# A change to a kernel

A Trainium2 kernel in raw Bass. Each change is traced through the code before it is run; then its result is given, and at the end why.

## The inputs

From the reference program:

~~~python
kernel_name = 'mk_early_fusion_d1_tok_img512_r4_073b1d'
~~~

The reference program's inputs, by name, type and shape:

~~~text
x: float32 [16, 3, 176, 208]
txt: float32 [16, 128, 128]
L0_tok_W: float32 [128, 768]
L0_tok_b: float32 [128]
L0_tok_cls_token: float32 [1, 1, 128]
L0_tok_pos_emb: float32 [1, 144, 1]
L0_attn_in_w: float32 [512, 128]
L0_attn_in_b: float32 [512]
L0_attn_conv_w: float32 [256, 1, 4]
L0_attn_conv_b: float32 [256]
L0_attn_xp_w: float32 [288, 256]
L0_attn_xp_b: float32 [288]
L0_attn_dt_w: float32 [256, 256]
L0_attn_dt_b: float32 [256]
L0_attn_A_log: float32 [256, 16]
L0_attn_D_skip: float32 [256]
L0_attn_out_w: float32 [128, 256]
L0_attn_out_b: float32 [128]
L0_attn_ln_g: float32 [128]
L0_attn_ln_b: float32 [128]
L0_ffn_Wr: float32 [128, 8]
L0_ffn_W1: float32 [8, 128, 512]
L0_ffn_b1: float32 [8, 512]
L0_ffn_W2: float32 [8, 512, 128]
L0_ffn_b2: float32 [8, 128]
~~~

## The kernel

This version passes the check below. Parts that the changes do not touch are left out, as marked.

~~~python
from contextlib import ExitStack
import concourse.bass as bass
from concourse import mybir
ALU = mybir.AluOpType
ACT = mybir.ActivationFunctionType
AX = mybir.AxisListType
F32 = mybir.dt.float32
BF16 = mybir.dt.bfloat16
I32 = mybir.dt.int32
P = 128
B = 16
NPATCH = 143
TI = NPATCH + 1
T = TI + 128
KT = 6
NH = 2
NS = 16
KC = 4
E = 8
FT = 4
# ... lines 21 to 24 left out
NG = B * T // UNIT
TILES = E * CAP // P
AHEAD = 3
ROW = P + E
SETS = 6
# ... lines 30 to 35 stand in the diff
NSTEP = NBITS // 2
S_GONE = -104.0
HEAD = 17
REST = T - HEAD
SEG = REST + 1
# ... lines 41 to 43 left out
V_INB, V_CB, V_DTIN, V_DTB, V_D, V_OUTB, V_LNG, V_LNB, V_EPS, V_LE, V_B1 = 0, 4, 6, 8, 10, 12, 13, 14, 15, 16, 17
NV = V_B1 + E * FT
def each_batch(eng, body):
    body(0, 0, True)
    body(1, 1, True)
    with eng.Fori(1, B // 2) as i:
        for s in range(2):
            body(i * 2 + s, s, False)
def pipelined(eng, *steps):
    lag = max(g for _, g in steps)
    start = lag + 2 + lag % 2
    def turn(i):
        for body, g in steps:
            if 0 <= i - g < B:
                body(i - g, (i - g) % 2)
    for i in range(start):
        turn(i)
    with eng.Fori(start // 2, B // 2) as k:
        for p in range(2):
            for body, g in steps:
                body(k * 2 + (p - g), (p - g) % 2)
    for i in range(B, B + lag):
        turn(i)
def freed(eng, sem, b, back, per=1):
    if not isinstance(b, int):
        eng.wait_ge(sem, b * per + (1 - back) * per)
    elif b >= back:
        eng.wait_ge(sem, min(b + 1 - back, B) * per)
def nothing(*_):
    pass
def build_program(nc, patches, txt, tokw, tok_rows, tok_cols, vecs, inw, convw, xpw, xprow, xpb, dtw, alog, outw, wr,
# ... lines 75 to 79 left out
    dt_tab = [nc.dram_tensor(f"dt_tab{g}", [P * NH, 2, QUAD, REST], F32, kind="Internal").ap()
              for g in range(B // QUAD)]
    carry_tab = nc.dram_tensor("carry_tab", [P * PAIRS, CARRY], F32, kind="Internal").ap()
    with ExitStack() as ctx:
        def sb(name, shape, dt=F32):
            return ctx.enter_context(nc.sbuf_tensor(name, shape, dt))
        def sem(name):
            return ctx.enter_context(nc.semaphore(name))
        psum = ctx.enter_context(nc.psum_tensor("psum", [P, 8 * 512], F32))
        bank = [psum[:, i * 512:(i + 1) * 512] for i in range(8)]
        WORK = 15232
        first = sb("first", [P, 2 * KT * TI + KT * P + 2 * NH * T])
        work = sb("work", [P, WORK])
        xn = sb("xn", [P, B, T])
        xs = sb("xs", [P, B, NH, T])
        dt = sb("dt", [P, B, NH, T])
        dtx = sb("dtx", [P, B, NH, T])
        vec = sb("vec", [P, NV])
        nvec = sb("nvec", [P, 2 * NH])
        ident = sb("ident", [P, P])
        tri = sb("tri", [P, P])
        meanm = sb("meanm", [P, P])
# ... lines 102 to 107 stand in the diff
        xprow_s = sb("xprow_s", [P, NH, NH * P])
        wdt = sb("wdt", [P, NH, NH * P])
        dt_bias = sb("dt_bias", [P, NH])
        dtw_s = sb("dtw_s", [P, NH, NH * P])
        outw_s = sb("outw_s", [P, NH, P])
        convw_s = sb("convw_s", [P, NH * KC])
        negA = sb("negA", [P, NH, NS])
        wr_s = sb("wr_s", [P, E])
        group = sb("group", [P, P])
        below = sb("below", [P, P])
        steps = sb("steps", [P, NSTEP, WAYS - 1], I32)
        lowx = sb("lowx", [P, P], BF16)
        def view(arr, off, *shape, rows=P, dtype=F32):
# ... lines 121 to 123 left out
            v = arr[0:rows, off:off + (size if dtype != BF16 else size // 2)]
            if dtype != F32:
                v = v.bitcast(dtype)
# ... lines 127 to 131 left out
        class Scratch:
            def __init__(self, off=B * T):
                self.off = off
            def take(self, *shape, **kw):
                size = 1
                for d in shape:
                    size *= d
                v = view(work, self.off, *shape, **kw)
                self.off += size if kw.get("dtype") != BF16 else size // 2
                assert self.off <= WORK, self.off
                return v
            def two(self, *shape, **kw):
                return [self.take(*shape, **kw) for _ in range(2)]
        def row(arr, b):
            return arr[:, bass.ds(b, 1), :].rearrange("p o t -> p (o t)")
        def both(arr, b):
            return arr[:, bass.ds(b, 1), :, :].rearrange("p o h t -> p (o h) t")
        stage_done = [sem(f"stage{k}_done") for k in range(3)]
# ... lines 150 to 152 left out
        passed = sem("passed")
        def apart(eng):
            eng.sem_inc(passed, 1)
        block = ctx.enter_context(nc.Block())
        class Norm:
            def __init__(self, name, src, dst, src_ok, m):
                self.src, self.dst, self.src_ok, self.turn = src, dst, src_ok, (self, 1)
                self.mean, self.cent, self.sq, self.var, self.log, self.rstd, self.out = (
                    sem(f"{name}_{n}") for n in ("mean", "cent", "sq", "var", "log", "rstd", "out"))
# ... lines 162 to 172 left out
            def act_square(self, b, s):
# ... lines 174 to 176 left out
                act.activation(self.sqb[s], row(self.dst, b), ACT.Square).then_inc(self.sq, 1)
            def act_rstd(self, b, s):
                act = nc.scalar
                act.wait_ge(self.var, b + 1)
                act.activation(self.logb[s], bank[6][:, 0:T], ACT.Ln, bias=vec[:, V_EPS:V_EPS + 1]).then_inc(
# ... lines 182 to 184 left out
                act.activation(self.rsb[s], self.logb[s], ACT.Exp, scale=-0.5).then_inc(self.rstd, 1)
            def dve_center(self, b, s):
# ... lines 187 to 190 left out
            def dve_scale(self, b, s):
# ... lines 192 to 194 left out
        (consts_in, late_in, tok_mm, tok_ev, in_mm, in_ev, conv_tap, conv_ok, c_exp, c_log, c_sig, x_ok, pads_ok,
         nvec_ok, negA_exp, negA_ok, h_saved) = (
            sem(n) for n in ("consts_in", "late_in", "tok_mm", "tok_ev", "in_mm", "in_ev", "conv_tap", "conv_ok",
                             "c_exp", "c_log", "c_sig", "x_ok", "pads_ok", "nvec_ok", "negA_exp", "negA_ok",
                             "h_saved"))
        batch_in = [sem(f"batch_in{s}") for s in range(2)]
# ... lines 201 to 203 left out
        dlog = [view(first, 2 * KT * TI + KT * P + i * NH * T, NH, T) for i in range(2)]
        tokr_s = m.take(P, rows=3)
        tokc_s = m.take(TI, rows=3)
        xpad = m.two(NH, T + KC - 1)
        norm_in = Norm("norm_in", hT, xn, tok_ev, m)
        EARLY = [(vec[:, :], vecs), (tokw_s, tokw), (tokr_s, tok_rows), (tokc_s, tok_cols), (meanm[:, :], mean_c),
                 (inw_s[:, :], inw), (convw_s[:, :], convw)]
        LATE = [(ident[:, :], ident_c), (xpw_s[:, :, :], xpw), (xprow_s[:, :, :], xprow), (xpb_s[:, :], xpb),
                (dtw_s[:, :, :], dtw), (negA[:, :, :], alog), (outw_s[:, :, :], outw), (wr_s[:, :], wr),
# ... lines 213 to 225 stand in the diff
                pe.wait_ge(late_in, 16 * len(LATE))
                for a in range(NH):
                    for k in range(NH):
                        mm = nc.tensor.matmul(bank[(4, 7)[a]][:, 0:NH * P], xprow_s[:, k, a * P:(a + 1) * P],
                                              dtw_s[:, k, :], start=(k == 0), stop=(k == NH - 1))
                    mm.then_inc(w_mm, 1)
                for h in range(NH):
                    for k in range(NH):
                        mm = nc.tensor.matmul(bank[1][:, h:h + 1], dtw_s[:, k, h * P:(h + 1) * P],
# ... lines 235 to 241 stand in the diff
                for k in range(NH):
                    mm = nc.tensor.matmul(bank[1][0:32, 0:T], xpw_s[:, k, :], both(xs, b)[:, k, :],
                                          start=(k == 0), stop=(k == NH - 1))
                mm.then_inc(xp_mm, 1)
            def steps(b, s):
                if isinstance(b, int) and b == 0:
                    setup()
                pe.wait_ge(x_ok, b + 1)
                freed(pe, dt_relu, b, 1, NH)
                for h in range(NH):
                    for k in range(NH):
                        mm = nc.tensor.matmul(bank[(4, 7)[h]][:, 0:T], wdt[:, k, h * P:(h + 1) * P],
                                              both(xs, b)[:, k, :], start=(k == 0), stop=(k == NH - 1))
                mm.then_inc(dt_mm, 1)
            return steps, rows
        def steps_act(act):
            def setup(b, s):
                if not (isinstance(b, int) and b == 0):
                    return
                act.wait_ge(late_in, 16 * len(LATE))
                nc.scalar.activation(negA[:, :, :], negA[:, :, :], ACT.Exp).then_inc(negA_exp, 1)
# ... lines 263 to 269 stand in the diff
                apart(act)
                for h in range(NH):
                    a = nc.scalar.activation(both(dt, b)[:, h, :], bank[(4, 7)[h]][:, 0:T], ACT.Abs,
                                             bias=dt_bias[:, h:h + 1])
                a.then_inc(dt_abs, 1)
            def sp_e(b, s):
                act.wait_ge(dt_abs, b + 1)
                apart(act)
                nc.scalar.activation(both(dt, b), both(dt, b), ACT.Exp, scale=-1.0).then_inc(dt_exp, 1)
            def sp_l(b, s):
                act.wait_ge(dt_exp, b + 1)
                freed(act, dt_ok, b, 2)
                apart(act)
                nc.scalar.activation(dlog[s], both(dt, b), ACT.Ln, bias=1.0).then_inc(dt_log, 1)
            def rows(b, s):
                act.wait_ge(xp_mm, b + 1)
                if not (isinstance(b, int) and b < 2):
# ... lines 287 to 298 stand in the diff
                    return
                nc.vector.memset(xhalf[:, :], 1.0).then_inc(xph_ok, 1)
# ... lines 301 to 306 stand in the diff
                nc.vector.tensor_tensor(dt_bias[:, :], bank[1][:, 0:NH], vec[:, V_DTB:V_DTB + NH],
                                        ALU.add).then_inc(bias_ok, 1)
                dve.wait_ge(negA_exp, 1)
                nc.vector.tensor_scalar(negA[:, :, :], negA[:, :, :], -1.0, None, ALU.mult).then_inc(negA_ok, 1)
            def relu(b, s):
                dve.wait_ge(dt_abs, b + 1)
                freed(dve, dt_ok, b, 2)
# ... lines 314 to 334 stand in the diff
                apart(dve)
                nc.vector.tensor_tensor(both(dt, b), dlog[s], drel[s], ALU.add).then_inc(dt_ok, 1)
            def times_x(b, s):
# ... lines 338 to 344 stand in the diff
                if b >= 2:
                    sp.wait_ge(tok_mm, b - 1)
                sp.dma_start(pat[s], patches[b]).then_inc(batch_in[s], 16)
                sp.dma_start(hT[:, b, TI:T], txt[:, b, :]).then_inc(batch_in[s], 16)
            def keep_rows(b):
                s, g, j = b % 2, b // QUAD, b % QUAD
                sp.wait_ge(bcf_ev, b + 1)
                sp.dma_start(bc_head[:, b, :], bcf[s][:, 0:HEAD]).then_inc(bc_kept[s], 16)
                for a in range(2):
                    sp.dma_start(bc_tab[g][:, a, j, :], bcf[s][a * NS:(a + 1) * NS, HEAD:T]).then_inc(bc_kept[s], 16)
            def keep_dt(b):
                g, j = b // QUAD, b % QUAD
                sp.wait_ge(dtx_ok, b + 1)
                for a, arr in enumerate((dt, dtx)):
                    sp.dma_start(dt_tab[g].rearrange("(p h) a j t -> p h a j t", h=NH)[:, :, a, j, :],
                                 arr[:, b, :, HEAD:T]).then_inc(dt_kept, 16)
# ... lines 361 to 370 left out
        def start_pe(pe):
            pe.wait_ge(consts_in, 16 * len(EARLY))
            def tok(b, s):
# ... lines 374 to 376 left out
                for k in range(KT):
                    mm = nc.tensor.matmul(bank[0][:, 0:TI], tokw_s[:, k, :], pat[s][:, k, :], start=False,
                                          stop=(k == KT - 1))
                mm.then_inc(tok_mm, 1)
            def inproj(b, s):
                pe.wait_ge(norm_in.out, b + 1)
                freed(pe, in_ev, b, 1)
                for h in range(NH):
                    mm = nc.tensor.matmul(bank[2 + h][:, 0:T],
                                          inw_s[:, h * P:(h + 1) * P], row(xn, b), start=True, stop=True)
                mm.then_inc(in_mm, 1)
            steps, rows = steps_pe(pe)
            pipelined(pe, (norm_in.pe_mean, 1), (tok, 0), (inproj, 3), (norm_in.pe_var, 1), (steps, 6), (rows, 6))
        def start_act(act):
# ... lines 391 to 395 left out
            def evict(b, s):
                act.wait_ge(tok_mm, b + 1)
                nc.scalar.copy(row(hT, b)[:, 0:TI], bank[0][:, 0:TI]).then_inc(tok_ev, 1)
            def pad(b, s):
                act.wait_ge(in_mm, b + 1)
                freed(act, conv_ok, b, 2)
                for h in range(NH):
# ... lines 403 to 408 stand in the diff
                nc.scalar.activation(both(dtx, b), both(xs, b), ACT.Exp, scale=-1.0).then_inc(c_exp, 1)
            def c_l(b, s):
                act.wait_ge(c_exp, b + 1)
                apart(act)
                nc.scalar.activation(both(dtx, b), both(dtx, b), ACT.Ln, bias=1.0).then_inc(c_log, 1)
            def c_s(b, s):
# ... lines 415 to 424 stand in the diff
            dve.wait_ge(consts_in, 16 * len(EARLY))
            nc.vector.tensor_scalar(nvec[:, :], vec[:, V_INB:V_INB + 2 * NH], -1.0, None, ALU.mult).then_inc(nvec_ok, 1)
# ... lines 427 to 450 stand in the diff
        m = Scratch(0)
        s_rowB, s_rowC = m.two(PAIRS // 2 * B * HEAD)
        s_mask = m.take(QUAD * SEG)
# ... lines 454 to 459 stand in the diff
        at += PAIRS * CARRY
        s_max, s_live, s_ones, s_cnt = (view(first, at + i * PAIRS, PAIRS) for i in range(4))
        at += 4 * PAIRS
        s_tab = view(first, at, PAIRS + 3)
        at += PAIRS + 3
# ... lines 465 to 469 left out
        s_idx = view(first, at + 16, 4, dtype=I32)
        s_jI = view(first, at + 20, 4, dtype=I32)
        at += 24
        live = view(first, at, PAIRS, rows=1, dtype=I32)
# ... lines 474 to 478 left out
        S = {n: sem(f"scan_{n}") for n in ("clip", "src", "out", "logsum", "inp", "state", "decay", "gate", "ltail",
                                           "htail", "wpad", "ysum", "added", "picked")}
        rows_in = [sem(f"scan_rows{i}") for i in range(5)]
        first_in = [sem(f"scan_first{g}") for g in range(B // QUAD)]
        packed = [sem(f"scan_packed{g}") for g in range(B // QUAD)]
        (s_set, s_masked, s_apad, s_flag, s_flagged, s_base, s_list, s_listed, s_tabbed, s_mine_in, s_skip) = (
            sem(n) for n in ("scan_set", "scan_mask", "scan_apad", "scan_flag", "scan_flagged", "scan_base", "scan_list",
# ... lines 486 to 490 left out
        def until(eng, name, value):
            if not isinstance(value, int) or value > 0:
                eng.wait_ge(S[name], value)
        class Head:
            def __init__(self, n):
                self.k = self.n = n
                self.w, self.L = n % 4, n % 2
                self.clips, self.used = 2 * n + 2, n + 1
            def flat(self, buf):
                return buf[:, 0:B * NH * HEAD]
            body = flat
            def decays(self, buf):
                return self.flat(buf).rearrange("p (s t) -> p s t", t=HEAD)[:, :, 1:]
            def half(self, buf, q):
                n = B * NH * HEAD // 2
                return buf[:, q * n:(q + 1) * n]
            def log_half(self, buf, h):
                return self.flat(buf).rearrange("p (b h t) -> p b h t", h=NH, t=HEAD)[:, :, h, :]
            def both(self, arr):
                return arr[:, :, :, 0:HEAD]
            def tokens(self, arr, q):
                return arr[:, q * (B // 2):(q + 1) * (B // 2), :, 0:HEAD]
            def row(self, rows):
                return rows[:, self.n * B * HEAD:(self.n + 1) * B * HEAD].rearrange(
                    "p (b o t) -> p b o t", b=B, o=1).to_broadcast([P, B, NH, HEAD])
            def tail(self, a):
                return s_carry[:, self.n, :, a * B:(a + 1) * B].rearrange("p h b -> p b h")
            def last(self, buf):
                return self.flat(buf).rearrange("p (b h t) -> p b h t", h=NH, t=HEAD)[:, :, :, HEAD - 1]
        class Rest:
            def flat(self, buf):
                return buf
            def seg(self, buf):
                return buf.rearrange("p (s t) -> p s t", t=SEG)
            def body(self, buf):
                return self.seg(buf)[:, :, 1:]
            decays = body
            def pads(self, buf):
                return self.seg(buf)[:, :, 0]
        class First(Rest):
# ... lines 531 to 534 left out
                self.clips, self.chunk, self.used = clips + 3, chunk, chunk + 16
            def row(self, rows):
                g, j = self.i // 2, self.i % 2
                at = g // 2 * (NS // 2 * B * HEAD) + (g % 2 * 2 + j) * 2 * REST
                return rows[:, at:at + 2 * REST].rearrange("p (b o t) -> p b o t", b=2, o=1).to_broadcast(
                    [P, 2, NH, REST])
            def both(self, arr):
                return arr[:, 2 * self.i:2 * self.i + 2, :, HEAD:]
            def by_half(self, buf):
                return buf.rearrange("p (b h t) -> p b h t", h=NH, t=SEG)
            def log_half(self, buf, h):
                return self.by_half(buf)[:, :, h, 1:]
            def tail(self, a):
                return s_carry[:, 0, :, a * B + 2 * self.i:a * B + 2 * self.i + 2].rearrange("p h b -> p b h")
            def pads(self, buf):
                return self.by_half(buf)[:, :, :, 0]
        class Pack(Rest):
# ... lines 552 to 556 left out
            def part(self, arr, a):
                return arr[:, self.region * QUAD:(self.region + 1) * QUAD, :, :].rearrange("p b h t -> p (b h t)")[
                    :, a * QUAD * REST:(a + 1) * QUAD * REST].rearrange("p (b t) -> p b t", b=QUAD)
            def sums(self, h, q):
                return bank[(4 if h and self.last else 6) + q][:, 0:2 * REST]
# ... lines 562 to 588 left out
        def scan_sync(sp):
# ... lines 590 to 608 left out
            sp.wait_ge(s_set, 6)
# ... lines 610 to 615 left out
        def scan_pe(pe):
# ... lines 617 to 620 left out
                nc.tensor.matmul(bank[7][:, L_ALL:L_ALL + 1], meanm[:, :], s_tab[:, PAIRS - 1:PAIRS], start=True,
                                 stop=True).then_inc(s_base, 1)
            def listed(value):
                pe.wait_ge(s_list, value)
                nc.tensor.matmul(bank[7][:, L_LIST:L_LIST + PAIRS + 3], s_hot, s_tab, start=True,
# ... lines 626 to 634 stand in the diff
                                          start=False, stop=(x.k == NS - 1))
                mm.then_inc(S["ysum"], 1)
            def add_first(x):
                for q in range(2):
# ... lines 639 to 646 stand in the diff
                                     x.body(s_w[x.w])[:, q * NH:(q + 1) * NH, :], start=False,
                                     stop=True).then_inc(S["ysum"], 1)
            def add_pack(x):
                def before(h, q):
                    if x.last and h:
                        until(pe, "added", x.chunk - 2)
                        until(pe, "decay", x.k + 1)
                    else:
                        until(pe, "added", x.chunk + (2 * h + q - 1))
                    b = x.g * QUAD + 2 * q
                    nc.tensor.matmul(x.sums(h, q), ident[:, :], xs[:, b:b + 2, h, HEAD:], start=True,
                                     stop=False)
                def add(h, q):
                    nc.tensor.matmul(x.sums(h, q), s_sel[h],
                                     x.body(s_w[x.w])[:, 2 * q:2 * q + 2, :], start=False,
                                     stop=True).then_inc(S["ysum"], 1)
# ... lines 663 to 689 left out
        def scan_act(act):
            act.wait_ge(h_saved, 16)
            def decay(x):
                until(act, "logsum", x.k + 1)
                until(act, "state", x.k)
                apart(act)
                nc.scalar.activation(x.decays(psA), x.decays(psU), ACT.Exp).then_inc(S["decay"], 1)
            def gate(x):
                until(act, "logsum", x.k + 1)
                until(act, "inp", x.k)
                apart(act)
                nc.scalar.activation(x.body(psG), x.body(s_L[x.L]), ACT.Tanh, scale=0.5,
                                     bias=vec[:, V_LE:V_LE + 1]).then_inc(S["gate"], 1)
            def log_tail(x):
                until(act, "logsum", x.k + 1)
                nc.scalar.copy(x.tail(0), x.last(s_L[x.L])).then_inc(S["ltail"], 1)
            def state_tail(x):
                until(act, "state", x.k + 1)
                nc.scalar.copy(x.tail(1), x.last(s_w[x.w])).then_inc(S["htail"], 1)
            def state_pads(x, used, mine):
                if mine is None:
                    until(act, "htail", 1)
                else:
                    act.wait_ge(s_mine_in, mine)
                until(act, "ysum", used)
                apart(act)
                nc.scalar.copy(x.pads(s_w[x.w]), x.tail(1)).then_inc(S["wpad"], 1)
            def put_head(x):
                until(act, "ysum", x.used)
                for q in range(2):
                    nc.scalar.copy(x.tokens(xs, q), bank[6 + q][:, 0:B * HEAD].rearrange(
                        "p (b h t) -> p b h t", h=NH, t=HEAD)).then_inc(S["added"], 1)
            def put_first(x, q):
                until(act, "ysum", x.chunk + (q + 15))
                nc.scalar.copy(xs[:, 2 * x.i + q, :, HEAD:], bank[6 + q][:, 0:NH * REST].rearrange(
                    "p (h t) -> p h t", h=NH)).then_inc(S["added"], 1)
            def put_pack(x, h):
                for q in range(2):
                    until(act, "ysum", x.chunk + (2 * h + q + 15))
                    apart(act)
                    b = x.g * QUAD + 2 * q
                    nc.scalar.copy(xs[:, b:b + 2, h, HEAD:], x.sums(h, q).rearrange(
                        "p (b t) -> p b t", b=2)).then_inc(S["added"], 1)
            def put(x, part):
# ... lines 734 to 740 left out
            act.wait_ge(s_set, 6)
# ... lines 742 to 779 left out
        def scan_dve(dve):
            dve.wait_ge(h_saved, 16)
            nc.vector.memset(s_mask, 1.0).then_inc(s_set, 1)
            dve.wait_ge(s_set, 1)
            x = Head(0)
            for buf in (s_mask, psA):
                nc.vector.memset(x.flat(buf).rearrange("p (s t) -> p s t", t=HEAD)[:, :, 0:1], 0.0).then_inc(s_set, 1)
            nc.vector.memset(s_ones, 1.0).then_inc(s_set, 1)
            nc.vector.memset(s_tab[:, PAIRS + 2:PAIRS + 3], 1.0).then_inc(s_set, 1)
            nc.vector.tensor_copy(s_carry[:, :, :, 2 * B], negA[:, :, :].rearrange("p h n -> p n h")).then_inc(s_set, 1)
            nc.vector.tensor_copy(s_tab[:, PAIRS + 1:PAIRS + 2], lane[:, 0:1]).then_inc(s_set, 1)
# ... lines 791 to 797 stand in the diff
                    dve.wait_ge(s_mine_in, mine)
                    nc.vector.tensor_copy(x.pads(psU), x.tail(0)).then_inc(S["clip"], 1)
                    dve.wait_ge(packed[x.g], filled)
                    nc.vector.tensor_scalar(x.body(psU), x.part(dt, 0), s_mine[:, 2 * B:2 * B + 1], LOG_FLOOR,
                                            ALU.mult, ALU.max).then_inc(S["clip"], 1)
                    return
                if isinstance(x, First):
                    until(dve, "ltail", 1)
                    nc.vector.tensor_copy(x.pads(psU), x.tail(0)).then_inc(S["clip"], 1)
                for h in range(NH):
                    nc.vector.tensor_scalar(x.log_half(psU, h), x.both(dt)[:, :, h, :], negA[:, h, x.n:x.n + 1],
                                            LOG_FLOOR, ALU.mult, ALU.max).then_inc(S["clip"], 1)
            def log_sum(x):
# ... lines 811 to 816 left out
                nc.vector.tensor_tensor_scan(x.flat(s_L[x.L]), x.flat(s_mask), x.flat(psU), 0.0, ALU.mult,
                                             ALU.add).then_inc(S["logsum"], 1)
            def gated(x):
                until(dve, "gate", x.k + 1)
                until(dve, "src", x.k + 1)
                nc.vector.scalar_tensor_tensor(x.body(s_w[x.w]), x.body(psG), 1.0, x.body(s_w[x.w]), ALU.add,
                                               ALU.mult).then_inc(S["inp"], 1)
            def state(x, pad=None):
# ... lines 825 to 828 left out
                nc.vector.tensor_tensor_scan(x.flat(s_w[x.w]), x.flat(psA), x.flat(s_w[x.w]), 0.0, ALU.mult,
                                             ALU.add).then_inc(S["state"], 1)
            def set_mask():
                until(dve, "logsum", NS)
                nc.vector.memset(Head(0).flat(s_mask).rearrange("p (s t) -> p s t", t=HEAD)[:, :, 0:1], 1.0).then_inc(
# ... lines 834 to 889 left out
            def list_sel():
                for h in range(NH):
                    nc.vector.tensor_scalar(s_sel[h], lowx[:, :], 1024.0 + 512.0 * h, col(X_V), ALU.add,
                                            ALU.is_equal).then_inc(S["picked"], 1)
# ... lines 894 to 933 left out
        def scan_pool(pool):
            def source_head(x):
# ... lines 936 to 938 left out
                nc.gpsimd.tensor_tensor(
                    x.flat(s_w[x.w]).rearrange("p (b h t) -> p b h t", h=NH, t=HEAD), dtx[:, :, :, 0:HEAD],
                    x.row(s_rowB), ALU.mult).then_inc(S["src"], 1)
            def source_first(x, used):
                pool.wait_ge(first_in[x.i // 2], 32)
                until(pool, "ysum", used)
                nc.gpsimd.tensor_tensor(x.by_half(s_w[x.w])[:, :, :, 1:], x.both(dtx), x.row(s_rowB),
                                        ALU.mult).then_inc(S["src"], 1)
            def source_pack(x, used, filled):
# ... lines 948 to 950 left out
                nc.gpsimd.tensor_tensor(x.body(s_w[x.w]), x.part(dt, 1), x.part(dtx, 0), ALU.mult).then_inc(
                    S["src"], 1)
            def out_head(x):
# ... lines 954 to 956 left out
                nc.gpsimd.tensor_tensor(w, w, x.row(s_rowC), ALU.mult).then_inc(S["out"], 1)
            def out_first(x):
                until(pool, "state", x.k + 1)
                w = x.by_half(s_w[x.w])[:, :, :, 1:]
                nc.gpsimd.tensor_tensor(w, w, x.row(s_rowC), ALU.mult).then_inc(S["out"], 1)
            def out_pack(x):
# ... lines 963 to 965 left out
                nc.gpsimd.tensor_tensor(w, w, x.part(dtx, 1), ALU.mult).then_inc(S["out"], 1)
# ... lines 967 to 1036 left out
        (z_mm, z_exp, z_log, z_sig, z_gate, yz_ok, o_mm, o_ok, aff_ok, h2_ok, lg_mm, lg_ev, h_back) = (
            sem(n) for n in ("z_mm", "z_exp", "z_log", "z_sig", "z_gate", "yz_ok", "o_mm", "o_ok", "aff_ok", "h2_ok",
# ... lines 1039 to 1044 left out
        def block_pe(pe):
            def z(b, s):
                freed(pe, z_gate, b, 2)
                for h in range(NH):
                    mm = nc.tensor.matmul(bank[2 * s + h][:, 0:T], inw_s[:, (NH + h) * P:(NH + h + 1) * P],
                                          row(xn, b), start=True, stop=True)
                mm.then_inc(z_mm, 1)
            def outproj(b, s):
                pe.wait_ge(yz_ok, b + 1)
                freed(pe, o_ok, b, 1)
                for k in range(NH):
                    mm = nc.tensor.matmul(bank[4][:, 0:T], outw_s[:, k, :], both(dtx, b)[:, k, :],
                                          start=(k == 0), stop=(k == NH - 1))
                mm.then_inc(o_mm, 1)
# ... lines 1059 to 1064 left out
        def block_act(act):
            nc.scalar.preload_act_table_set("natural_log_exp_and_others")
            def z_e(b, s):
                act.wait_ge(z_mm, b + 1)
                freed(act, z_gate, b, 2)
                for h in range(NH):
                    a = nc.scalar.activation(zsig[s][:, h, :], bank[2 * s + h][:, 0:T], ACT.Exp, scale=-1.0,
                                             bias=nvec[:, NH + h:NH + h + 1])
                a.then_inc(z_exp, 1)
            def z_l(b, s):
                act.wait_ge(z_exp, b + 1)
                nc.scalar.activation(zsig[s], zsig[s], ACT.Ln, bias=1.0).then_inc(z_log, 1)
            def z_s(b, s):
                act.wait_ge(z_log, b + 1)
                nc.scalar.activation(zsig[s], zsig[s], ACT.Exp, scale=-1.0).then_inc(z_sig, 1)
            def logits(b, s):
                act.wait_ge(lg_mm, b + 1)
                nc.scalar.copy(row(lg, b), bank[7][0:E, 0:T]).then_inc(lg_ev, 1)
# ... lines 1083 to 1102 left out
        def block_pool(pool):
# ... lines 1104 to 1107 left out
            def gate_y(b, s):
                pool.wait_ge(z_gate, b + 1)
                apart(pool)
                nc.gpsimd.tensor_tensor(both(dtx, b), both(dtx, b), both(xs, b), ALU.mult).then_inc(yz_ok, 1)
# ... lines 1112 to 1116 left out
        lg_moved, rt_thr, rt_pe, rt_dve, rt_act, probs_mm, probs_cp, probs_in, b2_in, w_in = (
            sem(n) for n in ("lg_moved", "rt_thr", "rt_pe", "rt_dve", "rt_act", "probs_mm", "probs_cp", "probs_in",
                             "b2_in", "w_in"))
        C = {n: sem(f"slot_{n}") for n in ("made", "base", "first", "diff", "step", "mm", "count", "idx")}
# ... lines 1121 to 1160 left out
        t_cp, t_mm, t_ev, t_st = ({n: sem(f"rows_{w}_{n}") for n in "xh"} for w in ("cp", "mm", "ev", "st"))
# ... lines 1162 to 1177 left out
        def group_ev(act, i, n=UNIT):
            for a in "xh":
# ... lines 1180 to 1183 left out
                nc.scalar.copy(trow[a][:, 0:n // P, :], bk[:, 0:n].rearrange("p (j c) -> p j c", c=P)).then_inc(
# ... lines 1185 to 1201 left out
        def route_pe(pe):
            n = [0]
            def mm(out_, lhsT, rhs, ve, ac=0):
# ... lines 1205 to 1213 left out
            nc.tensor.transpose(bank[4][0:1, 0:P], col(C_MAX), ident[:, :]).then_inc(rt_pe, 1)
# ... lines 1215 to 1242 left out
        def route_act(act):
# ... lines 1244 to 1246 left out
            nc.scalar.activation(prob, lgr, ACT.Exp, bias=col(C_NEG), accum_out=col(C_SUM)).then_inc(rt_act, 1)
            act.wait_ge(probs_mm, 1)
            whole = bank[0][:, 0:(KB - 1) * P].rearrange("p (k e b) -> p k b e", k=KB - 1, e=E)
            nc.scalar.copy(probs_t[:, 0:1, :, :].rearrange("p k b e -> p (k b) e"), whole[:, 0, :, :]).then_inc(
                probs_cp, 1)
            nc.scalar.copy(probs_t[:, 1:2, :, :].rearrange("p k b e -> p (k b) e"), whole[:, 1, :, :]).then_inc(
                probs_cp, 1)
            rest = T - (KB - 1) * P
            nc.scalar.copy(probs_t[0:rest, KB - 1:KB, :, :].rearrange("p k b e -> p (k b) e"),
                           bank[0][0:rest, (KB - 1) * P:KB * P].rearrange("p (e b) -> p b e", e=E)).then_inc(probs_cp, 1)
# ... lines 1257 to 1266 left out
            nc.scalar.copy(diff[:, 0:T], bank[5][:, 0:T]).then_inc(C["diff"], 1)
# ... lines 1268 to 1329 left out
        M = {n: sem(f"moe_{n}") for n in ("tr", "xe", "hid", "gelu", "out", "bias", "scaled")}
        gathered = [sem(f"gathered{i}") for i in range(3)]
        scattered = [sem(f"scattered{i}") for i in range(2)]
        def slot_bank(i):
            return bank[(7, 0, 1, 2)[i % 4] if i < AHEAD * TPU else 7]
        def reach_dve(dve, u):
# ... lines 1336 to 1339 left out
            if u >= 2:
                dve.wait_ge(C["mm"], TPU * (u - 1))
            nc.vector.tensor_scalar(reach[u % 2], iota, unit_base[:, u:u + 1], None, ALU.is_ge).then_inc(C["step"], 1)
        def slot_pe(pe, i):
# ... lines 1344 to 1350 left out
            nc.tensor.matmul(slot_bank(i)[:, 0:T + 1], reach[u % 2][:, j * P:(j + 1) * P], diff, start=True,
                             stop=True).then_inc(C["mm"], 1)
        def slot_dve(dve, i):
            at = slot_bank(i)
            dve.wait_ge(C["mm"], i + 1)
# ... lines 1356 to 1390 left out
        def moe_pe(pe):
# ... lines 1392 to 1405 left out
            def outputs(u, js):
                if u >= 2:
                    pe.wait_ge(M["bias"], u - 1)
                for j in js:
                    for f in range(FT):
                        if j == 0:
                            pe.wait_ge(M["gelu"], FT * u + f + 1)
                        mm = nc.tensor.matmul(bank[5 + u % 2][:, j * P:(j + 1) * P],
                                              hid[u % 2][:, f, j * P:(j + 1) * P],
                                              w2_s[:, u // 2, f * P:(f + 1) * P], start=(f == 0), stop=(f == FT - 1))
                if j == TPU - 1:
                    mm.then_inc(M["out"], 1)
# ... lines 1418 to 1436 left out
        def moe_act(act):
            def channels(u):
# ... lines 1439 to 1441 left out
                nc.scalar.copy(xe[u % 2], bank[4][:, 0:UNIT]).then_inc(M["xe"], 1)
            def gelu(u):
                if u >= 2:
                    act.wait_ge(M["out"], u - 1)
                for f in range(FT):
                    act.wait_ge(M["hid"], FT * u + f + 1)
                    nc.scalar.activation(hid[u % 2][:, f, :], bank[f][:, 0:UNIT], ACT.Gelu,
                                         bias=vec[:, V_B1 + u // 2 * FT + f:V_B1 + u // 2 * FT + f + 1]).then_inc(
# ... lines 1450 to 1455 left out
        def moe_dve(dve):
            def weigh(u):
# ... lines 1458 to 1460 left out
                nc.vector.tensor_tensor(
                    oute[u % 2], bank[5 + u % 2][:, 0:UNIT].rearrange("p (j c) -> p j c", c=P),
                    b2_s[:, u // 2:u // 2 + 1, :].to_broadcast([P, TPU, P]), ALU.add).then_inc(M["bias"], 1)
                dve.wait_ge(M["bias"], u + 1)
# ... lines 1465 to 1597 left out
~~~

## The check

Each version is built for the chip and then run in the instruction-level simulator with its race detector on. The run must end, and the outputs must be finite and agree with the reference within bounds. A version can fail by a data race, a semaphore race, a deadlock, NaN or inf, wrong values, a read of memory that it has not written, or a refusal by the build. The simulator fills memory that was never written with NaN and refuses most reads of bytes that still belong to an earlier tile.

## Change 1, to the kernel above

~~~diff
--- before.py
+++ after.py
@@ -30,6 +30,7 @@
 LOG_FLOOR = -13.815510557964274
 LOG_EPS_HALF = 9.210340371976184
 SERIES_BELOW = 1.0 / 128
+THIRD_ROOT = 3.0 ** -0.5
 KB = -(-T // P)
 NBITS = 30
 WAYS = 4
@@ -102,6 +103,7 @@
         xpb_s = sb("xpb_s", [32, 1])
         xhalf = sb("xhalf", [32, 1])
         xph = sb("xph", [32, 1])
+        series_at = sb("series_at", [P, 1])
         lane = sb("lane", [P, 2], BF16)
         inw_s = sb("inw_s", [P, 2 * NH * P])
         xpw_s = sb("xpw_s", [P, NH, 32])
@@ -213,13 +215,13 @@
                 (lane[:, :], place_c[:, 0:2]), (group[:, :], group_c), (below[:, :], below_c),
                 (steps[:, :, :], steps_c), (lowx[:, :], iota_c)]
         (w_mm, w_ev, bias_ok, xp_mm, bcf_ev, dt_mm, dt_abs, dt_exp, dt_log, dt_relu, dt_ser, dt_mask, dt_sel, dt_ok,
-         dtx_ok, xph_ok, y_ok) = (sem(n) for n in (
+         dtx_ok, xph_ok, tap_ok) = (sem(n) for n in (
              "w_mm", "w_ev", "bias_ok", "xp_mm", "bcf_ev", "dt_mm", "dt_abs", "dt_exp", "dt_log", "dt_relu",
-             "dt_ser", "dt_mask", "dt_sel", "dt_ok", "dtx_ok", "xph_ok", "y_ok"))
+             "dt_ser", "dt_mask", "dt_sel", "dt_ok", "dtx_ok", "xph_ok", "tap_ok"))
         bc_kept = [sem(f"bc_kept{s}") for s in range(2)]
         dt_kept = sem("dt_kept")
         drel = m.two(NH, T)
-        dser, dmask = m.take(NH, T), m.take(NH, T, dtype=I32)
+        dser, dmask = m.two(NH, T), m.take(NH, T, dtype=I32)
         bcf = [view(work, WORK - (2 - i) * T, T, rows=32) for i in range(2)]
         def steps_pe(pe):
             def setup():
@@ -235,7 +237,7 @@
                                               vec[:, V_DTIN + k:V_DTIN + k + 1], start=(k == 0), stop=(k == NH - 1))
                 mm.then_inc(w_mm, 1)
                 pe.wait_ge(w_ev, NH)
-                pe.wait_ge(bias_ok, 1)
+                pe.wait_ge(bias_ok, 2)
             def rows(b, s):
                 freed(pe, bcf_ev, b, 1)
                 apart(pe)
@@ -263,7 +265,7 @@
                 for a in range(NH):
                     act.wait_ge(w_mm, a + 1)
                     nc.scalar.copy(wdt[:, a, :], bank[(4, 7)[a]][:, 0:NH * P]).then_inc(w_ev, 1)
-                act.wait_ge(bias_ok, 1)
+                act.wait_ge(bias_ok, 2)
                 act.wait_ge(xph_ok, 3)
             def sp_a(b, s):
                 act.wait_ge(dt_mm, b + 1)
@@ -287,12 +289,13 @@
                     act.wait_ge(bc_kept[s], b * 24 - s * 24)
                 nc.scalar.activation(bcf[s], bank[1][0:32, 0:T], ACT.Identity, bias=xph[:, :],
                                      scale=xhalf[:, :]).then_inc(bcf_ev, 1)
-            def skip(b, s):
-                act.wait_ge(dtx_ok, b + 1)
-                for h in range(NH):
-                    nc.scalar.activation(both(xs, b)[:, h, :], both(xs, b)[:, h, :], ACT.Copy,
-                                         scale=vec[:, V_D + h:V_D + h + 1]).then_inc(y_ok, 1)
-            return setup, sp_a, sp_e, sp_l, rows, skip
+            def sp_q(b, s):
+                act.wait_ge(dt_exp, b + 1)
+                freed(act, dt_sel, b, 2)
+                apart(act)
+                nc.scalar.activation(dser[s], both(dt, b), ACT.Square, scale=THIRD_ROOT,
+                                     bias=series_at[:, :]).then_inc(dt_ser, 1)
+            return setup, sp_a, sp_e, sp_l, sp_q, rows
         def steps_dve(dve):
             def setup(b, s):
                 if not (isinstance(b, int) and b == 0):
@@ -301,6 +304,7 @@
                 dve.wait_ge(xph_ok, 1)
                 nc.vector.memset(xhalf[0:NS, :], 0.5).then_inc(xph_ok, 1)
                 dve.wait_ge(xph_ok, 2)
+                nc.vector.memset(series_at[:, :], -0.75 * THIRD_ROOT).then_inc(bias_ok, 1)
                 dve.wait_ge(late_in, 16 * len(LATE))
                 nc.vector.tensor_tensor(xph[:, :], xpb_s[:, :], xhalf[:, :], ALU.mult).then_inc(xph_ok, 1)
                 dve.wait_ge(w_mm, NH + 1)
@@ -314,21 +318,19 @@
                 for h in range(NH):
                     nc.vector.tensor_scalar(drel[s][:, h, :], bank[(4, 7)[h]][:, 0:T], dt_bias[:, h:h + 1], 0.0,
                                             ALU.add, ALU.max).then_inc(dt_relu, 1)
-            def series(b, s):
+            def small(b, s):
                 freed(dve, dt_sel, b, 1)
                 dve.wait_ge(dt_exp, b + 1)
-                nc.vector.tensor_scalar(dser, both(dt, b), 1.0 / 3, -0.5, ALU.mult, ALU.add).then_inc(dt_ser, 1)
                 nc.vector.tensor_scalar(dmask, both(dt, b), SERIES_BELOW, None, ALU.is_lt).then_inc(dt_mask, 1)
-            def series_end(b, s):
-                dve.wait_ge(dt_ser, 3 * b + 1)
-                nc.vector.tensor_tensor(dser, dser, both(dt, b), ALU.mult).then_inc(dt_ser, 1)
-                dve.wait_ge(dt_ser, 3 * b + 2)
-                nc.vector.scalar_tensor_tensor(dser, dser, 1.0, both(dt, b), ALU.add, ALU.mult).then_inc(dt_ser, 1)
-                dve.wait_ge(dt_ser, 3 * b + 3)
+            def series(b, s):
+                dve.wait_ge(dt_ser, 2 * b + 1)
+                nc.vector.scalar_tensor_tensor(dser[s], dser[s], 0.8125, both(dt, b), ALU.add, ALU.mult).then_inc(
+                    dt_ser, 1)
+                dve.wait_ge(dt_ser, 2 * b + 2)
                 dve.wait_ge(dt_mask, b + 1)
                 dve.wait_ge(dt_log, b + 1)
                 apart(dve)
-                nc.vector.copy_predicated(dlog[s], dmask, dser).then_inc(dt_sel, 1)
+                nc.vector.copy_predicated(dlog[s], dmask, dser[s]).then_inc(dt_sel, 1)
             def total(b, s):
                 dve.wait_ge(dt_sel, b + 1)
                 dve.wait_ge(dt_relu, NH * b + NH)
@@ -338,7 +340,7 @@
                 dve.wait_ge(dt_ok, b + 1)
                 apart(dve)
                 nc.vector.tensor_tensor(both(dtx, b), both(dt, b), both(xs, b), ALU.mult).then_inc(dtx_ok, 1)
-            return setup, relu, series, series_end, total, times_x
+            return setup, relu, small, series, total, times_x
         def start_sync(sp):
             def load(b):
                 s = b % 2
@@ -403,6 +405,12 @@
                     a = nc.scalar.activation(xpad[s][:, h, KC - 1:], bank[2 + h][:, 0:T], ACT.Identity,
                                              bias=vec[:, V_INB + h:V_INB + h + 1])
                 a.then_inc(in_ev, 1)
+            def tap(b, s):
+                act.wait_ge(in_ev, b + 1)
+                for h in range(NH):
+                    nc.scalar.activation(both(xs, b)[:, h, :], xpad[s][:, h, 0:T], ACT.Identity,
+                                         scale=convw_s[:, h * KC:h * KC + 1],
+                                         bias=vec[:, V_CB + h:V_CB + h + 1]).then_inc(tap_ok, 1)
             def c_e(b, s):
                 act.wait_ge(conv_ok, b + 1)
                 apart(act)
@@ -415,10 +423,10 @@
                 act.wait_ge(c_log, b + 1)
                 apart(act)
                 nc.scalar.activation(both(dtx, b), both(dtx, b), ACT.Exp, scale=-1.0).then_inc(c_sig, 1)
-            setup, sp_a, sp_e, sp_l, rows, skip = steps_act(act)
-            pipelined(act, (c_e, 5), (norm_in.act_square, 1), (c_l, 5), (evict, 0), (c_s, 5), (pad, 3),
-                      (norm_in.act_rstd, 1), (setup, 6), (sp_a, 6), (rows, 6), (sp_e, 6), (sp_l, 6),
-                      (skip, 9))
+            setup, sp_a, sp_e, sp_l, sp_q, rows = steps_act(act)
+            act.wait_ge(pads_ok, 2)
+            pipelined(act, (c_e, 5), (tap, 4), (norm_in.act_square, 1), (c_l, 5), (evict, 0), (c_s, 5), (pad, 3),
+                      (norm_in.act_rstd, 1), (setup, 6), (sp_a, 6), (rows, 6), (sp_e, 6), (sp_l, 6), (sp_q, 6))
         def start_dve(dve):
             for s in range(2):
                 nc.vector.memset(xpad[s][:, :, 0:KC - 1], 0.0).then_inc(pads_ok, 1)
@@ -427,24 +435,23 @@
             dve.wait_ge(pads_ok, 2)
             def conv(b, s):
                 dve.wait_ge(in_ev, b + 1)
-                for k in range(KC):
+                for k in range(1, KC):
                     for h in range(NH):
                         tap = convw_s[:, h * KC + k:h * KC + k + 1]
                         x_k, to = xpad[s][:, h, k:k + T], both(xs, b)[:, h, :]
-                        if k == 0:
-                            a = nc.vector.tensor_scalar(to, x_k, tap, vec[:, V_CB + h:V_CB + h + 1], ALU.mult,
-                                                        ALU.add)
+                        if k == 1:
+                            dve.wait_ge(tap_ok, b * NH + (h + 1))
                         else:
-                            dve.wait_ge(conv_tap, b * 7 + (NH * k + h - 1))
-                            a = nc.vector.scalar_tensor_tensor(to, x_k, tap, to, ALU.mult, ALU.add)
+                            dve.wait_ge(conv_tap, b * 5 + (NH * (k - 2) + h + 1))
+                        a = nc.vector.scalar_tensor_tensor(to, x_k, tap, to, ALU.mult, ALU.add)
                         a.then_inc(conv_ok if k == KC - 1 and h == NH - 1 else conv_tap, 1)
             def silu(b, s):
                 dve.wait_ge(c_sig, b + 1)
                 apart(dve)
                 nc.vector.tensor_tensor(both(xs, b), both(xs, b), both(dtx, b), ALU.mult).then_inc(x_ok, 1)
-            setup, relu, series, series_end, total, times_x = steps_dve(dve)
-            pipelined(dve, (relu, 7), (norm_in.dve_scale, 3), (series, 7), (norm_in.dve_center, 1),
-                      (series_end, 7), (conv, 4), (total, 7), (silu, 5), (times_x, 7), (setup, 6))
+            setup, relu, small, series, total, times_x = steps_dve(dve)
+            pipelined(dve, (relu, 7), (norm_in.dve_scale, 3), (small, 7), (norm_in.dve_center, 1),
+                      (series, 7), (conv, 4), (total, 7), (silu, 5), (times_x, 7), (setup, 6))
         def start_pool(pool):
             for dst, src in LATE:
                 pool.dma_start(dst, src).then_inc(late_in, 16)
@@ -454,6 +461,7 @@
         s_w = [m.take(QUAD * SEG) for _ in range(4)]
         s_hot = m.take(P)
         s_sel = m.two(P)
+        s_skipD = m.two(P)
         s_L = [view(first, i * QUAD * SEG, QUAD * SEG) for i in range(2)]
         at = 2 * QUAD * SEG
         s_carry = view(first, at, NS, NH, CARRY)
@@ -626,9 +634,12 @@
                                  stop=True).then_inc(s_listed, 1)
             def add_head(x):
                 if x.k == 0:
+                    pe.wait_ge(s_set, 10)
                     for q in range(2):
-                        nc.tensor.matmul(bank[6 + q][:, 0:B * HEAD], ident[:, :], x.tokens(xs, q), start=True,
-                                         stop=False)
+                        by_half = bank[6 + q][:, 0:B * HEAD].rearrange("p (b h t) -> p b h t", h=NH, t=HEAD)
+                        for h in range(NH):
+                            nc.tensor.matmul(by_half[:, :, h, :], s_skipD[h], x.tokens(xs, q)[:, :, h, :],
+                                             start=(h == 0), stop=False)
                 until(pe, "out", x.k + 1)
                 for q in range(2):
                     mm = nc.tensor.matmul(bank[6 + q][:, 0:B * HEAD], ident[:, :], x.half(s_w[x.w], q),
@@ -639,8 +650,9 @@
                     until(pe, "added", x.chunk + (q - 1))
                     if x.i == 0 and q:
                         pe.wait_ge(s_list, LIST_ALL)
-                    nc.tensor.matmul(bank[6 + q][:, 0:NH * REST], ident[:, :], xs[:, 2 * x.i + q, :, HEAD:],
-                                     start=True, stop=False)
+                    for h in range(NH):
+                        nc.tensor.matmul(bank[6 + q][:, h * REST:(h + 1) * REST], s_skipD[h],
+                                         xs[:, 2 * x.i + q, h, HEAD:], start=(h == 0), stop=False)
                 until(pe, "out", x.k + 1)
                 for q in range(2):
                     nc.tensor.matmul(bank[6 + q][:, 0:NH * REST], ident[:, :],
@@ -791,7 +803,10 @@
             dve.wait_ge(s_set, 7)
             nc.vector.tensor_scalar(tri[:, :], lowx[:, :], s_tab[:, PAIRS + 1:PAIRS + 2], None, ALU.is_gt).then_inc(
                 s_set, 1)
-            dve.wait_ge(s_set, 8)
+            for h in range(NH):
+                nc.vector.tensor_scalar(s_skipD[h], ident[:, :], vec[:, V_D + h:V_D + h + 1], None,
+                                        ALU.mult).then_inc(s_set, 1)
+            dve.wait_ge(s_set, 10)
             def clip(x, mine=None, filled=None):
                 until(dve, "decay", x.k)
                 if isinstance(x, Pack):
~~~

### Trace

1. Inventory, in the diff's order.
- Constant `THIRD_ROOT`.
- SBUF `series_at` [P,1].
- Semaphore `y_ok` is gone and `tap_ok` is new. `dser` becomes two slots in `work`.
- PE and ACT setup wait `bias_ok` 2.
- ACT: `skip` is removed, and `sp_q` (Square into `dser[s]`, increments `dt_ser`) is added.
- DVE setup memsets `series_at`.
- DVE: `small` and `series` replace `series` and `series_end`, with `dt_ser` waits at 2b+1 and 2b+2.
- ACT: `tap` writes `xs`, the list gains `tap` and `sp_q` and loses `skip`, and a `pads_ok` wait is added.
- DVE `conv` runs k = 1..3, with `conv_tap` counted by 5.
- Scan: `s_skipD` two [P] in `work`. `add_head` and `add_first` use it in banks 6 and 7. `s_set` goes up to 10.

2. Arithmetic of the series. `sp_q` gives (e/√3 − 0.75/√3)² = e²/3 − e/2 + 0.1875. Adding 0.8125 gives 1 − e/2 + e²/3, and times e this is the former polynomial. Rounding is near 1e-7 relative. The values hold.

3. `series_at` and `bias_ok`. The DVE memset increments `bias_ok` to 1 and the `dt_bias` add makes it 2. ACT waits 2 in setup before `sp_a(0)`, so `series_at` has its writer before `sp_q(0)`. Both increments come from DVE, and both waits ask for the total.

4. Slots of `dser`. `sp_q(b)` does `freed(act, dt_sel, b, 2)`, which waits `dt_sel` at b−1. The select of b−2 is then over, and it was the last reader of slot b%2. `sp_q` reads `dt(b)` after `dt_exp`. `total(b)` overwrites `dt(b)` only after `dt_sel` b+1, which follows the Square. The buffer itself is well guarded.

5. Who can meet the waits on `dt_ser`? ACT adds one per batch in `sp_q`. DVE adds one in `series` at the `scalar_tensor_tensor`. DVE then waits `dt_ser, 2 * b + 2`, meant for its own increment, before `copy_predicated(dlog[s], dmask, dser[s])`.
For b=0: `sp_q(0)` makes it 1, and the DVE wait for 1 passes. The wait for 2 is meant for DVE's own op, yet `sp_q(1)` also adds one. Is `sp_q(1)` held until `series(0)` has incremented? Its own guard is `freed(act, dt_sel, 1, 2)`. With b=1 below back=2 it waits on nothing.
For b=5: `sp_q(6)` waits `dt_sel` ≥ 5, which is the select of batch 4. The count is then 5 (DVE, batches 0..4) plus 7 (ACT, 0..6) = 12 = 2·5+2, without the batch 5 DVE increment.

6. Could an indirect chain close it? `sp_q(b+1)` is in ACT turn i = b+7, and `series(b)` is in DVE turn i. The ACT waits in that turn ahead of `sp_q` are these, beside `evict(i)`, which needs `tok(i)`, and the waits of `c_l`, `c_s` and `sp_e` on ACT's own steps.
- `c_e(i-5)` needs `conv(i-5)`, which is DVE turn i−1.
- `tap(i-4)` needs its own `in_ev`.
- `act_square` and `act_rstd` of i−1 need at most `dve_center(i-1)`, which precedes `series` in the DVE list. Some of their lines are left out.
- `pad(i-3)` needs `inproj`, hence `dve_scale(i-3)`, also earlier than `series`.
- `sp_a(b+1)` needs `dt_mm`, whose PE guard `freed(pe, dt_relu, b, 1, NH)` needs `relu(b)`, the first step of the DVE turn.
- `rows` needs `xp_mm` and the `bc_kept` history.
- `sp_l(b+1)` has `freed(act, dt_ok, b, 2)`, which reaches only `total(b-1)`.

None of these reaches the `scalar_tensor_tensor` of `series(b)`. The DVE increment and the increment of `sp_q(b+1)` are unordered, and either can take the count to 2b+2.

7. Consequence. The Trainium skill's Vector engine page says the drain between DVE ops does not make a same-engine read after write safe. So `copy_predicated` needs a wait that really names the previous op. If ACT is ahead, the wait passes while `dser[s]` is still being written. The other waits there, `dt_mask` and `dt_log`, do not cover it.
The former form had three increments per batch, all by DVE, so this ambiguity is new. The 2b+1 wait is sound: DVE itself has given exactly b, ACT increments in its own order, and b+1 of them imply `sp_q(b)`.

8. `tap` and `conv`. `tap_ok` comes only from ACT, and the wait b·2+h+1 is exact. `conv_tap` per batch gets 6−1 = 5. At k=2, h=0 the wait is 5b+1, after (1,0). At k=3, h=1 it is 5b+4, after (2,1). `pads_ok` 2 is waited by ACT before its reads of the pads. `pad` refills an `xpad` slot after `conv_ok` b−1, and that conv followed its `tap`. `tap(i-4)` follows `pad(i-4)` of the previous ACT turn, and `conv(i-4)` needs it within the same turn. No cycle appears.

9. Removing `skip`. No printed line waits `y_ok`. `xs` stays unscaled until the scan. `add_head` covers the HEAD tokens and `add_first` covers HEAD: for all batches, i = 0..7. `add_pack` keeps `ident`, because `put_first` has already stored D·x plus the sums. D is therefore applied once.

10. PSUM flags. At h=0, `start=True` clears the bits of the whole bank. At h=1, `start=False` lands on other columns with clear bits and overwrites. The later `ident` matmul adds on all columns. In `add_first` the columns are 0:255 and 255:510, inside one bank. This is the PSUM page's idiom of disjoint columns, so it is sound.

11. `s_set`: 1, then 2 and 3 (two buffers), 4, 5, 6, 7, tri 8, skipD 9 and 10. PE waits 10 before the first read of `s_skipD`. Space, taking PAIRS=32 and QUAD=4 as the slices suggest: 8704 + 1024 + 4096 + 128 + 256 + 256 = 14464 words, under 15232 and below `bcf` at 14688. That fits.

12. Weighing. The scan half and the convolution half hold. The fault is the shared `dt_ser`: from the first batches, the wait for 2b+2 can be met by ACT's next Square instead of DVE's own op. The possible early read of `dser` is its result, but the ambiguous wait is met first. The forecast is that the race detector reports a semaphore race on `dt_ser`.

Verdict before the run: it fails with a semaphore race (chance of passing: 5 in 100).

### Result

The version failed with a semaphore race.

~~~text
SemaphoreRace: Activation (I-2398) increments semaphore 140:dt_ser from 2 to 3 and is not ordered after DVE (I-4088)'s wait for it >= 2, which can be met by DVE (I-4085) (incremented it to 2) and also by this update: on hardware the wait may pass after either.
~~~

## Trying a fix

Step 5 found this fault: DVE (I-4088) is the `dt_ser` wait for 2 in `series(0)`, DVE (I-4085) its `scalar_tensor_tensor`, and Activation (I-2398), from 2 to 3, `sp_q(1)`. DVE's own increment must leave ACT's semaphore; `dt_mask`, which only DVE raises, can carry it.

~~~diff
--- before.py
+++ after.py
@@ -324,9 +324,8 @@
                 nc.vector.tensor_scalar(dmask, both(dt, b), SERIES_BELOW, None, ALU.is_lt).then_inc(dt_mask, 1)
             def series(b, s):
-                dve.wait_ge(dt_ser, 2 * b + 1)
+                dve.wait_ge(dt_ser, b + 1)
                 nc.vector.scalar_tensor_tensor(dser[s], dser[s], 0.8125, both(dt, b), ALU.add, ALU.mult).then_inc(
-                    dt_ser, 1)
-                dve.wait_ge(dt_ser, 2 * b + 2)
-                dve.wait_ge(dt_mask, b + 1)
+                    dt_mask, 1)
+                dve.wait_ge(dt_mask, 2 * b + 2)
                 dve.wait_ge(dt_log, b + 1)
                 apart(dve)
~~~

`dt_ser` now rises once per batch, by ACT alone. `dt_mask` rises twice, in `small(b)` and then `series(b)`, both on DVE, and `small(b+1)` follows the wait for 2b+2. That wait covers mask and product. No semaphore or buffer is added and no other printed line waits on `dt_mask`. The remaining risk is a fault in the tap or scan half that the first report hid; the counts there hold, so a pass is likely. Chance of passing: 87 in 100.

The patched version passed the check.

The run confirms that the reported race is gone and that no second fault stood behind it in this check; the patched version was not run on a chip. The patch cures the fault: `dt_ser` counts only `sp_q`, and `dt_mask` counts two DVE ops in order. It gives up no overlap and keeps the change. A new semaphore for the product would serve as well, at the cost of one more.

## Why change 1 failed

For a wait for at least a count, an increment that it did not count, and that can supply the count in place of one that it counted, is safe only when it is ordered after the wait, or after the increments that the wait counted. The race detector applies this rule. Before the change all three increments per batch came from DVE, and its own waits kept them in order.

A chip can be harmed (not run). If the wait passes early, `copy_predicated(dlog[s], dmask, dser[s])` directly follows the op that writes `dser[s]`. The Trainium skill's VectorE page reports stale tail columns for such a same-engine read.

The trace in hindsight. The forecast before the run was right, and by the real cause. Step 5 decided it, with `freed` at b = 1 below back = 2. Its later case also recounts: 5 from DVE plus 7 from ACT is 12, the value waited for at b = 5.

Step 6 partly rested on left-out first lines of the norm steps; the message settles that no order exists there for the reported pair. Step 9's range i = 0..7 and step 11's PAIRS = 32 and QUAD = 4 were inferred. The space total 14464 recounts with them. The message does not test the scan half; the patched version, which keeps that half as the change wrote it, passed with it.

To carry over. When a second engine comes to raise a semaphore, as when one step of a chain moves but keeps the shared count, check for each wait whether an increment that it does not count can supply the count in place of the op that the wait is meant for. Such an increment does no harm if it is ordered after the wait, or after the increments that the wait counted.
